# First full raw-Bass version of a relational graph-attention layer with residual layernorm: projection tables, two edge passes, and a finishing pass

A Trainium2 kernel in raw Bass, reviewed for correctness before it was run.

## The reference

~~~python
import numpy as np
import jax
import jax.numpy as jnp
def _softmax(x, axis=-1):
    return jax.nn.softmax(x, axis=axis)
def _gelu(x):
    return jax.nn.gelu(x, approximate=True)
def _silu(x):
    return jax.nn.silu(x)
def _sigmoid(x):
    return jax.nn.sigmoid(x)
def _layernorm(x, axis=-1, eps=1e-05):
    m = jnp.mean(x, axis=axis, keepdims=True)
    v = jnp.var(x, axis=axis, keepdims=True)
    return (x - m) / jnp.sqrt(v + eps)
def _scatter_add(tgt, idx, src, axis=0):
    return tgt.at[idx].add(src)
def _segment_sum(src, seg, n):
    return jax.ops.segment_sum(src, seg, n)
kernel_name = 'mk_gnn_resnorm_d1_gnn_r8_258065'
def setup_inputs(seed: int=0):
    np.random.seed(seed)
    _w = jnp.asarray
    def _rec_inputs():
        import jax
        import jax.numpy as jnp
        _gk = jax.random.key(seed)
        x = -0.0003713 + 1 * jax.random.normal(jax.random.fold_in(_gk, 1), (6250, 256), jnp.float32)
        src = jax.random.randint(jax.random.fold_in(_gk, 2), (100000,), 0, 6250, jnp.int32)
        dst = jax.random.randint(jax.random.fold_in(_gk, 3), (100000,), 0, 6250, jnp.int32)
        _o = jnp.argsort(dst, stable=True)
        src = src[_o]
        dst = dst[_o]
        edge_type_5 = jax.random.randint(jax.random.fold_in(_gk, 12), (100000,), 0, 5, jnp.int32)
        return (x, src, dst, edge_type_5)
    x, src, dst, edge_type_5 = _rec_inputs()
    def _L0_gnn_setup():
        import jax, jax.numpy as jnp
        import numpy as np
        N = 6250
        E = 100000
        IN = 256
        HEADS = 4
        OUT = 64
        R = 5
        HD = HEADS * OUT
        key = jax.random.key(seed)
        ks = jax.random.split(key, 10)
        x = jax.random.normal(ks[0], (N, IN), jnp.float32)
        src = jax.random.randint(ks[1], (E,), 0, N, jnp.int32)
        dst = jax.random.randint(ks[2], (E,), 0, N, jnp.int32)
        edge_index = jnp.stack([src, dst])
        edge_type = jax.random.randint(ks[3], (E,), 0, R, jnp.int32)
        wlim = float(np.sqrt(6.0 / (IN + HD)))
        blim = float(1.0 / np.sqrt(IN))
        Wq = jax.random.uniform(ks[4], (R, IN, HD), jnp.float32, -wlim, wlim)
        Wk = jax.random.uniform(ks[5], (R, IN, HD), jnp.float32, -wlim, wlim)
        Wv = jax.random.uniform(ks[6], (R, IN, HD), jnp.float32, -wlim, wlim)
        bq = jax.random.uniform(ks[7], (R, HD), jnp.float32, -blim, blim)
        bk = jax.random.uniform(ks[8], (R, HD), jnp.float32, -blim, blim)
        bv = jax.random.uniform(ks[9], (R, HD), jnp.float32, -blim, blim)
        bias = jnp.zeros((HD,), jnp.float32)
        return {'x': x, 'edge_index': edge_index, 'edge_type': edge_type, 'Wq': Wq, 'bq': bq, 'Wk': Wk, 'bk': bk, 'Wv': Wv, 'bv': bv, 'bias': bias}
    _L0_gnn_all = _L0_gnn_setup()
    _L0_gnn_in = {k: v for k, v in _L0_gnn_all.items() if k in ('Wq', 'bq', 'Wk', 'bk', 'Wv', 'bv', 'bias')}
    del _L0_gnn_all
    return {'x': x, 'src': src, 'dst': dst, 'edge_type_5': edge_type_5, 'L0_gnn_Wq': _L0_gnn_in['Wq'], 'L0_gnn_bq': _L0_gnn_in['bq'], 'L0_gnn_Wk': _L0_gnn_in['Wk'], 'L0_gnn_bk': _L0_gnn_in['bk'], 'L0_gnn_Wv': _L0_gnn_in['Wv'], 'L0_gnn_bv': _L0_gnn_in['bv'], 'L0_gnn_bias': _L0_gnn_in['bias']}
def reference(x, src, dst, edge_type_5, L0_gnn_Wq, L0_gnn_bq, L0_gnn_Wk, L0_gnn_bk, L0_gnn_Wv, L0_gnn_bv, L0_gnn_bias):
    import jax
    import jax.numpy as jnp
    def _L0_gnn_ref(x, edge_index, edge_type, Wq, bq, Wk, bk, Wv, bv, bias):
        import jax, jax.numpy as jnp
        import numpy as np
        N = 6250
        E = 100000
        IN = 256
        HEADS = 4
        OUT = 64
        R = 5
        HD = HEADS * OUT
        scale = OUT ** (-0.5)
        Q = (jnp.einsum('nc,rch->rnh', x, Wq) + bq[:, None, :]).reshape(R, N, HEADS, OUT)
        K = (jnp.einsum('nc,rch->rnh', x, Wk) + bk[:, None, :]).reshape(R, N, HEADS, OUT)
        V = (jnp.einsum('nc,rch->rnh', x, Wv) + bv[:, None, :]).reshape(R, N, HEADS, OUT)
        src, dst = (edge_index[0], edge_index[1])
        q_i = Q[edge_type, dst]
        k_j = K[edge_type, src]
        v_j = V[edge_type, src]
        score = jnp.sum(q_i * k_j, axis=-1) * scale
        seg = dst * R + edge_type
        m = jax.ops.segment_max(score, seg, num_segments=N * R)
        e = jnp.exp(score - m[seg])
        s = jax.ops.segment_sum(e, seg, num_segments=N * R)
        alpha = e / s[seg]
        out = jax.ops.segment_sum(v_j * alpha[..., None], dst, num_segments=N)
        return out.reshape(N, HD) + bias
    edge_index = jnp.stack([src, dst])
    x = _layernorm(x + _L0_gnn_ref(x, edge_index, edge_type_5, L0_gnn_Wq, L0_gnn_bq, L0_gnn_Wk, L0_gnn_bk, L0_gnn_Wv, L0_gnn_bv, L0_gnn_bias), axis=-1)
    return x
_drawn_inputs = setup_inputs
def setup_inputs(seed=0):
    import zlib
    import numpy as np
    out = dict(_drawn_inputs(seed))
    spreads = {'L0_gnn_bias': (0.0, 0.1)}
    factors = {'L0_gnn_bq': 3.653, 'L0_gnn_bk': 8.0}
    for name, (base, spread) in spreads.items():
        noise = np.random.default_rng([zlib.crc32(name.encode()), seed]).standard_normal(out[name].shape)
        drawn = base * np.exp(spread * noise) if base else spread * noise
        out[name] = jnp.asarray(drawn.astype(out[name].dtype))
    for name, factor in factors.items():
        out[name] = (out[name] * factor).astype(out[name].dtype)
    return out
~~~

## The kernel

A first version; none has passed the check yet.

The kernel projects every node through five relations' K, V and Q weights into DRAM tables. It then walks the sorted edges in 782 tiles of 128, once to form scores and running segment maxima and once to accumulate exponentials and weighted values into a sum table. A last pass divides by the segment sums, adds bias and residual, and normalises each row. All engines run hand-written loops ordered by semaphores, with double-buffered node tiles, four rotating projection banks and a trash-row scheme for duplicate segments inside a tile.

~~~python
from contextlib import ExitStack
import concourse.bass as bass
from concourse import mybir
P = 128
def gnn_kernel(nc, x, src, dst, etype, Wq, bq, Wk, bk, Wv, bv, bias, out):
    f32, i32 = mybir.dt.float32, mybir.dt.int32
    ALU, ACT, AX = mybir.AluOpType, mybir.ActivationFunctionType, mybir.AxisListType
    N, C = x.shape
    R = Wq.shape[0]
    H, D = 4, C // 4
    E = src.shape[0]
    T = -(-E // P)
    FULL = E // T
    REST = E - FULL * T
    KC = C // P
    SEG = N * R
    TRASH = SEG + 1
    ROWS = -(-(TRASH + P) // P) * P
    W = C + H
    NT = -(-N // P)
    LASTN = N - (NT - 1) * P
    UNITS = 3 * R
    CH = 2 * C
    NCH = -(-UNITS // 2)
    NB = 4
    BIG = 3.0e38
    EPS = 1e-5
    SCALE = float(D) ** -0.5
    k_tab = nc.dram_tensor("k_tab", (SEG, C), f32).ap()
    v_tab = nc.dram_tensor("v_tab", (SEG, C), f32).ap()
    q_tab = nc.dram_tensor("q_tab", (SEG, C), f32).ap()
    max_tab = nc.dram_tensor("max_tab", (ROWS, H), f32).ap()
    sum_tab = nc.dram_tensor("sum_tab", (ROWS, W), f32).ap()
    sum_rows = sum_tab[0:SEG, :].rearrange("(n r) w -> n (r w)", r=R)
    tabs = [t.rearrange("(n r) c -> n (r c)", r=R) for t in (k_tab, v_tab, q_tab)]
    ctx = ExitStack()
    with ctx:
        def sb(name, shape, dt=f32):
            return ctx.enter_context(nc.sbuf_tensor(name, shape, dt))
        def pb(name, shape, dt=f32):
            return ctx.enter_context(nc.psum_tensor(name, shape, dt))
        def sem(name):
            return ctx.enter_context(nc.semaphore(name))
        w_sb = sb("w_sb", [P, KC, UNITS, C])
        b_sb = sb("b_sb", [P, UNITS, C])
        bias_sb = sb("bias_sb", [P, C])
        x_sb = sb("x_sb", [P, 2, C])
        xT_sb = sb("xT_sb", [P, KC, P])
        stage = sb("stage", [P, 2, UNITS * C])
        ident = sb("ident", [P, P])
        before = sb("before", [P, P])
        trash = sb("trash", [P, 1])
        part_i = sb("part_i", [P, 1], i32)
        low = sb("low", [P, H])
        zero = sb("zero", [P, W])
        src_i = sb("src_i", [P, T], i32)
        dst_i = sb("dst_i", [P, T], i32)
        typ_i = sb("typ_i", [P, T], i32)
        typ_f = sb("typ_f", [P, T])
        tmp_f = sb("tmp_f", [P, T])
        seg_f = sb("seg_f", [P, T])
        ix_all = sb("ix_all", [P, T, 3], i32)
        scat_all = sb("scat_all", [P, T], i32)
        scores = sb("scores", [P, T, H])
        ix = sb("ix", [P, 4], i32)
        key = sb("key", [P, 1])
        kt = sb("kt", [P, C])
        qt = sb("qt", [P, C])
        prod = sb("prod", [P, C])
        eq = sb("eq", [P, P])
        pen = sb("pen", [P, P])
        junk = sb("junk", [P, P])
        dup = sb("dup", [P, 1])
        first = sb("first", [P, 1])
        scat_f = sb("scat_f", [P, 1])
        sc = sb("sc", [P, H])
        masked = sb("masked", [P, H, P])
        m_old = sb("m_old", [P, H])
        m_tile = sb("m_tile", [P, H])
        m_new = sb("m_new", [P, H])
        diff = sb("diff", [P, H])
        pay = sb("pay", [P, W])
        tot = sb("tot", [P, W])
        fin_in = sb("fin_in", [P, R, W])
        fin_x = sb("fin_x", [P, C])
        rden = sb("rden", [P, R, H])
        wnum = sb("wnum", [P, R, C])
        y = sb("y", [P, C])
        stats = sb("stats", [P, 6])
        mv = sb("mv", [P, 2])
        std = sb("std", [P, 1])
        eps_t = sb("eps_t", [P, 1])
        rstd = sb("rstd", [P, 1])
        o_sb = sb("o_sb", [P, C])
        xT_ps = pb("xT_ps", [P, KC * P])
        banks = [pb(f"proj_ps{i}", [P, CH]) for i in range(NB)]
        key_ps = pb("key_ps", [P, P])
        srow_ps = pb("srow_ps", [P, H, P])
        tot_ps = pb("tot_ps", [P, W])
        s_const = sem("s_const")
        s_pool = sem("s_pool")
        s_init = sem("s_init")
        s_w = sem("s_w")
        s_edges = sem("s_edges")
        s_x = [sem("s_x0"), sem("s_x1")]
        s_xT = sem("s_xT")
        s_xTc = sem("s_xTc")
        s_proj = sem("s_proj")
        s_bank = sem("s_bank")
        s_staged = sem("s_staged")
        s_tab = sem("s_tab")
        s_dve = sem("s_dve")
        s_ix = sem("s_ix")
        s_kt, s_qt, s_mt = sem("s_kt"), sem("s_qt"), sem("s_mt")
        s_key = sem("s_key")
        s_krow = sem("s_krow")
        s_sc = sem("s_sc")
        s_srow = sem("s_srow")
        s_mnew = sem("s_mnew")
        s_mout = sem("s_mout")
        s_chA = sem("s_chA")
        s_ixB = sem("s_ixB")
        s_vB, s_mB = sem("s_vB"), sem("s_mB")
        s_diff = sem("s_diff")
        s_exp = sem("s_exp")
        s_pay = sem("s_pay")
        s_tot = sem("s_tot")
        s_totc = sem("s_totc")
        s_add = sem("s_add")
        s_chB = sem("s_chB")
        s_fin, s_finx, s_var, s_std, s_o, s_out, s_chF = (sem("s_fin"), sem("s_finx"), sem("s_var"), sem("s_std"), sem("s_o"),
                                                  sem("s_out"), sem("s_chF"))
        class Chain:
            def __init__(self, eng, sem, base=0):
                self.eng, self.sem, self.base, self.n = eng, sem, base, 0
            def __call__(self, ins):
                self.n += 1
                ins.then_inc(self.sem, 1)
                self.eng.wait_ge(self.sem, self.base + self.n)
        def signal(eng, ins, sem, value):
            ins.then_inc(sem, 1)
            eng.wait_ge(sem, value)
        def settled(eng):
            eng.wait_ge(s_const, 1)
        block = ctx.enter_context(nc.Block())
        LA, LB, LF = 13, 2, 8
        @block.gpsimd
        def _(pool):
            c = Chain(pool, s_pool)
            c(nc.gpsimd.memset(ident[:], 0.0))
            c(nc.gpsimd.affine_select(out=ident[:], in_=ident[:], compare_op=ALU.not_equal, fill=1.0,
                                      base=0, pattern=[[-1, P]], channel_multiplier=1))
            c(nc.gpsimd.memset(before[:], 1.0))
            c(nc.gpsimd.affine_select(out=before[:], in_=before[:], compare_op=ALU.is_gt, fill=0.0,
                                      base=0, pattern=[[-1, P]], channel_multiplier=1))
            c(nc.gpsimd.iota(part_i[:], [[1, 1]], base=TRASH, channel_multiplier=1))
            nc.gpsimd.memset(eps_t[:], EPS).then_inc(s_const, 1)
            pool.wait_ge(s_tab, 16 * 3 * NT)
            with pool.Fori(0, T) as t:
                pool.wait_ge(s_ix, t + 1)
                settled(pool)
                pool.indirect_dma_start(kt[:], None, k_tab,
                                        bass.IndirectOffsetOnAxis(ap=ix[:, 0:1], axis=0)).then_inc(s_kt, 16)
                pool.indirect_dma_start(qt[:], None, q_tab,
                                        bass.IndirectOffsetOnAxis(ap=ix[:, 1:2], axis=0)).then_inc(s_qt, 16)
                pool.wait_ge(s_mout, 16 * (t + 1))
                settled(pool)
                pool.indirect_dma_start(m_old[:], None, max_tab,
                                        bass.IndirectOffsetOnAxis(ap=ix[:, 2:3], axis=0)).then_inc(s_mt, 16)
                pool.wait_ge(s_mnew, t + 1)
                settled(pool)
                pool.indirect_dma_start(max_tab, bass.IndirectOffsetOnAxis(ap=ix[:, 3:4], axis=0),
                                        m_new[:], None).then_inc(s_mout, 16)
            with pool.Fori(0, T) as t:
                pool.wait_ge(s_ixB, t + 1)
                settled(pool)
                pool.indirect_dma_start(kt[:], None, v_tab,
                                        bass.IndirectOffsetOnAxis(ap=ix[:, 0:1], axis=0)).then_inc(s_vB, 16)
                pool.wait_ge(s_mout, 16 * (T + 1))
                pool.indirect_dma_start(m_old[:], None, max_tab,
                                        bass.IndirectOffsetOnAxis(ap=ix[:, 2:3], axis=0)).then_inc(s_mB, 16)
                pool.wait_ge(s_totc, t + 1)
                settled(pool)
                pool.wait_ge(s_add, 16 * (t + 1))
                settled(pool)
                pool.indirect_dma_start(sum_tab, bass.IndirectOffsetOnAxis(ap=ix[:, 3:4], axis=0),
                                        tot[:], None, compute_op=ALU.add).then_inc(s_add, 16)
        @block.sync
        def _(sp):
            for j, w in enumerate((Wk, Wv, Wq)):
                for k in range(KC):
                    sp.dma_start(w_sb[:, k, j * R:(j + 1) * R, :],
                                 w[:, k * P:(k + 1) * P, :].rearrange("r p c -> p r c")).then_inc(s_w, 16)
            for j, b in enumerate((bk, bv, bq)):
                sp.dma_start(b_sb[:, j * R:(j + 1) * R, :].rearrange("p r c -> p (r c)"),
                             b.rearrange("(o r) c -> o (r c)", o=1).broadcast_to([P, R * C])).then_inc(s_w, 16)
            sp.dma_start(bias_sb[:], bias.rearrange("(o c) -> o c", o=1).broadcast_to([P, C])).then_inc(s_w, 16)
            sp.wait_ge(s_init, 3)
            for a, v in ((src_i, src), (dst_i, dst), (typ_i, etype)):
                sp.dma_start(a[0:FULL, :], v[0:FULL * T].rearrange("(p t) -> p t", t=T)).then_inc(s_edges, 16)
                sp.dma_start(a[FULL:FULL + 1, 0:REST],
                             v[FULL * T:E].rearrange("(p t) -> p t", p=1)).then_inc(s_edges, 16)
            def load(t, n, slot, wait):
                if wait is not None:
                    sp.wait_ge(s_xT, wait)
                sp.dma_start(x_sb[0:n, slot, :], x[bass.ds(t * P, n), :]).then_inc(s_x[slot], 16)
            def store(t, n, slot):
                sp.wait_ge(s_staged, t + 1)
                for j in range(3):
                    sp.dma_start(tabs[j][bass.ds(t * P, n), :],
                                 stage[0:n, slot, j * R * C:(j + 1) * R * C]).then_inc(s_tab, 16)
            load(0, P, 0, None)
            load(1, P, 1, None)
            with sp.Fori(0, NT // 2 - 1) as i:
                for u in range(2):
                    store(2 * i + u, P, u)
                    load(2 * i + u + 2, P, u, 2 * i + u + 1)
            store(NT - 3, P, 0)
            load(NT - 1, LASTN, 0, NT - 2)
            store(NT - 2, P, 1)
            store(NT - 1, LASTN, 0)
            G = ROWS // P
            sp.wait_ge(s_init, 5)
            sp.dma_start(max_tab.rearrange("(p g) h -> p g h", g=G),
                         low[:, None, :].broadcast_to([P, G, H])).then_inc(s_mout, 16)
            sp.dma_start(sum_tab.rearrange("(p g) w -> p g w", g=G),
                         zero[:, None, :].broadcast_to([P, G, W])).then_inc(s_add, 16)
            sp.wait_ge(s_add, 16 * (T + 1))
            def finish(t, n):
                sp.wait_ge(s_o, t + 1)
                sp.dma_start(fin_in[0:n, :, :].rearrange("p r w -> p (r w)"),
                             sum_rows[bass.ds(t * P, n), :]).then_inc(s_fin, 16)
                sp.dma_start(fin_x[0:n, :], x[bass.ds(t * P, n), :]).then_inc(s_finx, 16)
                sp.wait_ge(s_o, t + 2)
                sp.dma_start(out[bass.ds(t * P, n), :], o_sb[0:n, :]).then_inc(s_out, 16)
            with sp.Fori(0, NT - 1) as t:
                finish(t, P)
            finish(NT - 1, LASTN)
            sp.wait_ge(s_out, 16 * NT)
        @block.tensor
        def _(pe):
            pe.wait_ge(s_const, 1)
            pe.wait_ge(s_w, 16 * (3 * KC + 4))
            def project(t, n, slot, loads):
                pe.wait_ge(s_x[slot], loads)
                pe.wait_ge(s_xTc, t + 1)
                for k in range(KC):
                    last = nc.tensor.transpose(xT_ps[:, k * P:k * P + n], x_sb[0:n, slot, k * P:(k + 1) * P],
                                               ident[0:n, 0:n])
                last.then_inc(s_xT, 1)
                pe.wait_ge(s_xTc, t + 2)
                for c in range(NCH):
                    w = min(CH, UNITS * C - c * CH)
                    pe.wait_ge(s_bank, NCH * t + c + 1)
                    for k in range(KC):
                        last = nc.tensor.matmul(banks[c % NB][0:n, 0:w], xT_sb[:, k, 0:n],
                                                w_sb[:, k, :, :].rearrange("p u c -> p (u c)")[:, c * CH:c * CH + w],
                                                start=(k == 0), stop=(k == KC - 1))
                    last.then_inc(s_proj, 1)
            with pe.Fori(0, NT // 2) as i:
                for u in range(2):
                    project(2 * i + u, P, u, 16 * (i + 1))
            project(NT - 1, LASTN, 0, 16 * (NT // 2 + 1))
            with pe.Fori(0, T) as t:
                pe.wait_ge(s_key, t + 1)
                nc.tensor.transpose(key_ps[:], key[:, 0:1].broadcast_to([P, P]), ident[:]).then_inc(s_krow, 1)
                pe.wait_ge(s_sc, t + 1)
                for h in range(H):
                    last = nc.tensor.transpose(srow_ps[:, h, :], sc[:, h:h + 1].broadcast_to([P, P]), ident[:])
                last.then_inc(s_srow, 1)
            with pe.Fori(0, T) as t:
                pe.wait_ge(s_key, T + t + 1)
                nc.tensor.transpose(key_ps[:], key[:, 0:1].broadcast_to([P, P]), ident[:]).then_inc(s_krow, 1)
                pe.wait_ge(s_pay, t + 1)
                nc.tensor.matmul(tot_ps[:], eq[:], pay[:], start=True, stop=True).then_inc(s_tot, 1)
        @block.scalar
        def _(act):
            act.wait_ge(s_init, 5)
            def copy_xT(t, n):
                act.wait_ge(s_xT, t + 1)
                act.wait_ge(s_proj, NCH * t + NCH)
                nc.scalar.copy(xT_sb[:, :, 0:n], xT_ps[:, :].rearrange("p (k n) -> p k n", n=P)[:, :, 0:n]
                               ).then_inc(s_xTc, 1)
            with act.Fori(0, NT - 1) as t:
                copy_xT(t, P)
            copy_xT(NT - 1, LASTN)
            with act.Fori(0, T) as t:
                act.wait_ge(s_diff, t + 1)
                nc.scalar.activation(pay[:, C:W], diff[:], ACT.Exp).then_inc(s_exp, 1)
            with act.Fori(0, NT) as t:
                act.wait_ge(s_var, t + 1)
                nc.scalar.activation(std[:], mv[:, 1:2], ACT.Sqrt, bias=eps_t[:]).then_inc(s_std, 1)
        @block.vector
        def _(dve):
            nc.vector.memset(src_i[:], 0).then_inc(s_init, 1)
            nc.vector.memset(dst_i[:], N).then_inc(s_init, 1)
            nc.vector.memset(typ_i[:], 0).then_inc(s_init, 1)
            nc.vector.memset(low[:], -BIG).then_inc(s_init, 1)
            nc.vector.memset(zero[:], 0.0).then_inc(s_init, 1)
            nc.vector.memset(stage[:, 0, 0:1], 0.0).then_inc(s_bank, NB)
            nc.vector.memset(xT_sb[:, 0, 0:1], 0.0).then_inc(s_xTc, 1)
            nc.vector.memset(stage[:, 0, 1:2], 0.0).then_inc(s_proj, NCH)
            nc.vector.memset(mv[:], 0.0).then_inc(s_o, 1)
            nc.vector.memset(fin_in[:], 0.0)
            dve.wait_ge(s_const, 1)
            dve.wait_ge(s_w, 16 * (3 * KC + 4))
            def stage_tile(t, n, slot, stored):
                if stored is not None:
                    dve.wait_ge(s_tab, stored)
                for c in range(NCH):
                    w = min(CH, UNITS * C - c * CH)
                    dve.wait_ge(s_proj, NCH * t + NCH + c + 1)
                    last = nc.vector.tensor_tensor(stage[0:n, slot, c * CH:c * CH + w], banks[c % NB][0:n, 0:w],
                                                   b_sb[0:n, :, :].rearrange("p u c -> p (u c)")[:, c * CH:c * CH + w],
                                                   ALU.add)
                    last.then_inc(s_bank, 1)
            stage_tile(0, P, 0, None)
            stage_tile(1, P, 1, None)
            with dve.Fori(1, NT // 2) as i:
                for u in range(2):
                    stage_tile(2 * i + u, P, u, 48 * (2 * i + u - 1))
            stage_tile(NT - 1, LASTN, 0, 48 * (NT - 2))
            dve.wait_ge(s_edges, 16 * 6)
            c = Chain(dve, s_dve)
            c(nc.vector.tensor_copy(typ_f[:], typ_i[:]))
            c(nc.vector.tensor_copy(tmp_f[:], src_i[:]))
            c(nc.vector.scalar_tensor_tensor(out=tmp_f[:], in0=tmp_f[:], scalar=float(R), in1=typ_f[:],
                                             op0=ALU.mult, op1=ALU.add))
            c(nc.vector.tensor_copy(ix_all[:, :, 0], tmp_f[:]))
            c(nc.vector.tensor_copy(tmp_f[:], dst_i[:]))
            c(nc.vector.scalar_tensor_tensor(out=seg_f[:], in0=tmp_f[:], scalar=float(R), in1=typ_f[:],
                                             op0=ALU.mult, op1=ALU.add))
            c(nc.vector.tensor_scalar(tmp_f[:], seg_f[:], float(SEG - 1), None, ALU.min))
            c(nc.vector.tensor_copy(ix_all[:, :, 1], tmp_f[:]))
            c(nc.vector.tensor_copy(ix_all[:, :, 2], seg_f[:]))
            c(nc.vector.tensor_copy(trash[:], part_i[:]))
            def equal(c, t, turn):
                signal(dve, nc.vector.tensor_copy(key[:], seg_f[:, bass.ds(t, 1)]), s_key, turn + t + 1)
                dve.wait_ge(s_krow, turn + t + 1)
                c(nc.vector.tensor_scalar(eq[:], key_ps[:], key[:, 0:1], None, ALU.is_equal))
            with dve.Fori(0, T) as t:
                c = Chain(dve, s_chA, t * LA)
                signal(dve, nc.vector.tensor_copy(ix[:, 0:3], ix_all[:, bass.ds(t, 1), :].rearrange("p o c -> p (o c)")), s_ix, t + 1)
                equal(c, t, 0)
                c(nc.vector.tensor_tensor(junk[:], eq[:], before[:], ALU.mult))
                c(nc.vector.tensor_reduce(dup[:], junk[:], AX.X, ALU.max))
                c(nc.vector.tensor_tensor(first[:], trash[:], key[:], ALU.subtract))
                c(nc.vector.scalar_tensor_tensor(out=scat_f[:], in0=first[:], scalar=dup[:, 0:1], in1=key[:],
                                                 op0=ALU.mult, op1=ALU.add))
                c(nc.vector.tensor_copy(ix[:, 3:4], scat_f[:]))
                c(nc.vector.tensor_copy(scat_all[:, bass.ds(t, 1)], scat_f[:]))
                dve.wait_ge(s_kt, 16 * (t + 1))
                dve.wait_ge(s_qt, 16 * (t + 1))
                c(nc.vector.tensor_tensor(prod[:], kt[:], qt[:], ALU.mult))
                c(nc.vector.tensor_reduce(sc[:], prod[:].rearrange("p (h d) -> p h d", h=H), AX.X, ALU.add))
                c(nc.vector.tensor_scalar(sc[:], sc[:], SCALE, None, ALU.mult))
                signal(dve, nc.vector.tensor_copy(scores[:, bass.ds(t, 1), :].rearrange("p o h -> p (o h)"), sc[:]), s_sc, t + 1)
                c(nc.vector.tensor_scalar(pen[:], eq[:], 1.0, BIG, ALU.subtract, ALU.mult))
                dve.wait_ge(s_srow, t + 1)
                c(nc.vector.tensor_tensor(masked[:], srow_ps[:], pen[:, None, :].broadcast_to([P, H, P]), ALU.add))
                c(nc.vector.tensor_reduce(m_tile[:], masked[:], AX.X, ALU.max))
                dve.wait_ge(s_mt, 16 * (t + 1))
                signal(dve, nc.vector.tensor_tensor(m_new[:], m_tile[:], m_old[:], ALU.max), s_mnew, t + 1)
                dve.wait_ge(s_mout, 16 * (t + 2))
                assert c.n == LA, c.n
            with dve.Fori(0, T) as t:
                c = Chain(dve, s_chB, t * LB)
                c(nc.vector.tensor_copy(ix[:, 0:3], ix_all[:, bass.ds(t, 1), :].rearrange("p o c -> p (o c)")))
                signal(dve, nc.vector.tensor_copy(ix[:, 3:4], scat_all[:, bass.ds(t, 1)]), s_ixB, t + 1)
                equal(c, t, T)
                dve.wait_ge(s_mB, 16 * (t + 1))
                signal(dve, nc.vector.tensor_tensor(diff[:], scores[:, bass.ds(t, 1), :].rearrange("p o h -> p (o h)"),
                                          m_old[:], ALU.subtract), s_diff, t + 1)
                dve.wait_ge(s_exp, t + 1)
                dve.wait_ge(s_vB, 16 * (t + 1))
                signal(dve, nc.vector.tensor_tensor(pay[:, 0:C].rearrange("p (h d) -> p h d", h=H),
                                          kt[:].rearrange("p (h d) -> p h d", h=H),
                                          pay[:, C:W].unsqueeze(2).broadcast_to([P, H, D]), ALU.mult), s_pay, t + 1)
                dve.wait_ge(s_tot, t + 1)
                signal(dve, nc.vector.tensor_copy(tot[:], tot_ps[:]), s_totc, t + 1)
                dve.wait_ge(s_add, 16 * (t + 2))
                assert c.n == LB, c.n
            def finish(t, n):
                c = Chain(dve, s_chF, t * LF)
                dve.wait_ge(s_fin, 16 * (t + 1))
                dve.wait_ge(s_finx, 16 * (t + 1))
                c(nc.vector.tensor_scalar(rden[0:n], fin_in[0:n, :, C:W], 1e-30, None, ALU.max))
                c(nc.vector.reciprocal(rden[0:n], rden[0:n]))
                for r in range(R):
                    last = nc.vector.tensor_tensor(wnum[0:n, r, :].rearrange("p (h d) -> p h d", h=H),
                                                   fin_in[0:n, r, 0:C].rearrange("p (h d) -> p h d", h=H),
                                                   rden[0:n, r, :].unsqueeze(2).broadcast_to([n, H, D]), ALU.mult)
                c(last)
                c(nc.vector.tensor_reduce(y[0:n, :], wnum[0:n].rearrange("p r c -> p c r"), AX.X, ALU.add))
                c(nc.vector.tensor_tensor(y[0:n, :], y[0:n, :], bias_sb[0:n, :], ALU.add))
                c(nc.vector.tensor_tensor(y[0:n, :], y[0:n, :], fin_x[0:n, :], ALU.add))
                c(nc.vector.bn_stats(stats[0:n, :], y[0:n, :]))
                settled(dve)
                signal(dve, nc.vector.bn_aggr(mv[0:n, :], stats[0:n, :]), s_var, t + 1)
                dve.wait_ge(s_std, t + 1)
                c(nc.vector.reciprocal(rstd[0:n], std[0:n]))
                signal(dve, nc.vector.tensor_scalar(o_sb[0:n, :], y[0:n, :], mv[0:n, 0:1], rstd[0:n, 0:1],
                                          ALU.subtract, ALU.mult), s_o, t + 2)
                assert c.n == LF, c.n
            with dve.Fori(0, NT - 1) as t:
                finish(t, P)
            finish(NT - 1, LASTN)
_INS = ["x", "src", "dst", "edge_type_5", "L0_gnn_Wq", "L0_gnn_bq", "L0_gnn_Wk", "L0_gnn_bk", "L0_gnn_Wv",
        "L0_gnn_bv", "L0_gnn_bias"]
def build(shapes):
    import concourse.bacc as bacc
    nc = bacc.Bacc("TRN2", target_bir_lowering=False, num_devices=1)
    args = [nc.dram_tensor(f"in_{n}", s, mybir.dt.from_np(d), kind="ExternalInput").ap() for n, s, d in shapes]
    out = nc.dram_tensor("out_0", shapes[0][1], mybir.dt.float32, kind="ExternalOutput").ap()
    gnn_kernel(nc, *args, out)
    return nc
def kernel(**inputs):
    import numpy as np
    from concourse.bass_utils import run_bass_kernel_spmd as run
    arrays = {f"in_{n}": np.ascontiguousarray(inputs[n]) for n in _INS}
    nc = build([(n, arrays[f"in_{n}"].shape, arrays[f"in_{n}"].dtype) for n in _INS])
    return run(nc, [arrays], core_ids=[0]).results[0]["out_0"]
~~~

## The check

The check is the build for the chip, then a run in the instruction-level simulator with its race detector on. The run must end, and the outputs must be finite and agree with the reference within bounds. The ways it can end:

A. it passes
B. a data race: two accesses to the same memory (SBUF, PSUM or DRAM) that nothing orders, a PSUM bank conflict among them
C. a semaphore race: a wait that different increments can meet, or an increment or clear that is not ordered with a wait and can change what the wait sees
D. deadlock or hang: instructions wait on each other for ever, whether the build finds the cycle, the simulator stops, or the run times out
E. NaN or inf turns up in an output or on the way
F. wrong values: finite, but they differ from the reference by more than the check allows
G. a read of memory that was never written or still holds another tile's data, or an access out of bounds
H. the build refuses the kernel: no space, an operand or instruction that the hardware rules do not allow, or a check of the builder such as low-precision accumulation
I. the chip stops the program with an error

## The review, before the run

Constants: T=782, FULL=127, REST=686, SEG=31250, ROWS=31488, W=260, NT=49, LASTN=106, UNITS=15, NCH=8, NB=4.

**Projection phase, traced first because all later work waits on it**

- `x_sb`: each slot has its own load semaphore. A reload waits for `s_xT`, so the transpose has read the slot. Safe.
- `xT_ps` and `xT_sb`: PE waits `s_xTc >= t+1` before transposing and `t+2` before multiplying. ACT waits `s_xT >= t+1` and `s_proj >= 8t+8`, which means all matmuls of tile t-1 are done. Safe.
- The seeds (`s_xTc` +1, `s_proj` +8, `s_bank` +4) cannot be confused with real increments. PE's first `s_proj` increment needs ACT's first copy, and that copy needs the +8.
- Projection banks: PE waits `s_bank >= 8t+c+1`. With the seed of 4, this means the chunk four places earlier has been staged. DVE waits `s_proj >= 8t+8+c+1`. Safe.
- The `stage` seed memsets are ordered before the staging writes through `s_bank` and `s_proj`.
- `s_w` receives 10 DMAs (160) and `s_edges` receives 6 (96). Both waits ask for the full total.

**`stage` to the tables (least trusted)**

SP's `store` opens with `sp.wait_ge(s_staged, t + 1)`. The producer should be DVE's `stage_tile`. Its loop ends in `last.then_inc(s_bank, 1)`, and nothing follows it.

Searching every block, `s_staged` appears only at its creation and in that wait. No `then_inc`, `signal` or `Chain` names it. It stays at 0 while the first store asks for 1.

Followed through the engines:
- SP issues the weights, biases, edges, `load(0)` and `load(1)`. It then enters its loop and stops in `store(0, ...)`. Neither `load(2)` nor any table DMA is issued.
- PE finishes tiles 0 and 1, then waits on `s_x[0] >= 32`, which stays at 16.
- ACT waits for `s_xT >= 3`.
- DVE stages tiles 0 and 1, then waits on `s_tab >= 48`, which stays at 0.
- Pool waits on `s_tab >= 16*3*NT` = 2352.

All five engines are blocked, and none can raise `s_staged`. No timing avoids this.

**Places behind that point**

- `s_tab` counts three DMAs per tile. With the missing signal restored, the partial wait `48*(2*i+u-1)` could be met partly by the next tile's DMAs. The Trainium skill's DMA page warns of exactly this for DMAs that share a semaphore. It is a latent semaphore race, unreachable here because no store is issued.
- `memset(fin_in[:])` carries no increment of its own. SP's later DMA into `fin_in` is ordered only indirectly. Also unreachable.
- Edge-loop counts agree: LA=13, LB=2 and LF=8 match the chained calls. `s_mout` and `s_add` each have one seed DMA and then one per tile.
- Padding edges use dst=N, giving segment 31250. Trash rows run from 31251 to 31378, below ROWS. Q indices are clamped to SEG-1.
- Duplicates in a tile: `before` keeps the lower-numbered partitions, so one row per key scatters to its true segment. The others go to distinct trash rows.
- Numerics: the maximum is finite (-3e38 seed), the denominator is clamped at 1e-30, and indices stay far below 2^24.

**Build**

- SBUF comes to roughly 150 KiB per partition.
- PSUM needs eight banks if each tensor is padded to a bank, which just fits.
- Projection matmuls are at most 512 fp32 columns, and no DVE instruction takes two PSUM inputs.
- Compute increments of 4 and 8 are unusual against the skill overview's rule of one per compute increment. This leaves a small chance of a refusal.

Before the stall, no unordered access turned up in tiles 0 and 1, so the hang should be the first failure.

Chances: A 1%, B 3%, C 3%, D 86%, E 1%, F 1%, G 1%, H 4%, I 0%.

Forecast: D

## The result

The version deadlocked.

~~~text
DeadlockException: Deadlock detected!
simulate(): machine quiescent with 5 timeline(s) still parked — deadlock:
  core 0 I-67: parked on SemWait { wait: SyncWait { sync_type: semaphore, id: 112, ant_name: Some("s_tab"), wait_mode: sem_ge_imm, wait_value: Some(2352), wait_reg: None }, receive_overhead_ns: 8 }
  core 0 I-900: parked on SemWait { wait: SyncWait { sync_type: semaphore, id: 111, ant_name: Some("s_staged"), wait_mode: sem_ge_reg, wait_value: None, wait_reg: Some("SP_tmp_150") }, receive_overhead_ns: 0 }
  core 0 I-908: parked on SemWait { wait: SyncWait { sync_type: semaphore, id: 105, ant_name: Some("s_x0"), wait_mode: sem_ge_reg, wait_value: None, wait_reg: Some("PE_tmp_255") }, receive_overhead_ns: 12 }
  core 0 I-914: parked on SemWait { wait: SyncWait { sync_type: semaphore, id: 107, ant_name: Some("s_xT"), wait_mode: sem_ge_reg, wait_value: None, wait_reg: Some("Activation_tmp_429") }, receive_overhead_ns: 4 }
  core 0 I-918: parked on SemWait { wait: SyncWait { sync_type: semaphore, id: 112, ant_name: Some("s_tab"), wait_mode: sem_ge_reg, wait_value: None, wait_reg: Some("DVE_tmp_520") }, receive_overhead_ns: 11 }
  The program has branches, so an instruction said to be still to come may never run.
  Core 0: SP is stuck at I-900 (FusedRegOps, just before kernel.py:210): s_staged (Sem111) is 0 and must be >= 1. Nothing found on this core adds to it.
  Core 0: DVE is stuck at I-918 (FusedRegOps, just before kernel.py:313): s_tab (Sem112) is 0 and must be >= 48. SP I-159 (DMACopy, kernel.py:210) would add 16, but comes 1 instruction after I-900, where SP is stuck; 14 more instructions would add to it.
  Core 0: PL is stuck at I-67 (RegisterMove, just after kernel.py:157): s_tab (Sem112) is 0 and must be >= 2352. SP I-159 (DMACopy, kernel.py:210) would add 16, but comes 1 instruction after I-900, where SP is stuck; 14 more instructions would add to it.
  Core 0: PE is stuck at I-908 (FusedRegOps, just before kernel.py:248): s_x0 (Sem105) is 16 and must be >= 32. SP I-171 (DMACopy, kernel.py:206) would add 16, but comes 5 instructions after I-900, where SP is stuck; 1 more instruction would add to it.
  Core 0: ACT is stuck at I-914 (FusedRegOps, just before kernel.py:282): s_xT (Sem107) is 2 and must be >= 3. PE I-264 (Matmult, kernel.py:248) adds 1 on each pass of its loop, and PE is stuck in that loop at I-908; 2 more instructions would add to it.
~~~

## The repair

A later version passed the same check. Against the failing version:

~~~diff
--- before.py
+++ after.py
@@ -15,7 +15,8 @@
     KC = C // P
     SEG = N * R
     TRASH = SEG + 1
-    ROWS = -(-(TRASH + P) // P) * P
+    ROWS = -(-(TRASH + P) // (6 * P)) * 6 * P
+    FILLS = 6
     W = C + H
     NT = -(-N // P)
     LASTN = N - (NT - 1) * P
@@ -51,8 +52,8 @@
         before = sb("before", [P, P])
         trash = sb("trash", [P, 1])
         part_i = sb("part_i", [P, 1], i32)
-        low = sb("low", [P, H])
-        zero = sb("zero", [P, W])
+        low = sb("low", [P, ROWS // P * H])
+        zero = sb("zero", [P, ROWS // P // FILLS * W])
         src_i = sb("src_i", [P, T], i32)
         dst_i = sb("dst_i", [P, T], i32)
         typ_i = sb("typ_i", [P, T], i32)
@@ -107,8 +108,7 @@
         s_xTc = sem("s_xTc")
         s_proj = sem("s_proj")
         s_bank = sem("s_bank")
-        s_staged = sem("s_staged")
-        s_tab = sem("s_tab")
+        s_tab = [sem("s_tab0"), sem("s_tab1")]
         s_dve = sem("s_dve")
         s_ix = sem("s_ix")
         s_kt, s_qt, s_mt = sem("s_kt"), sem("s_qt"), sem("s_mt")
@@ -133,15 +133,18 @@
         class Chain:
             def __init__(self, eng, sem, base=0):
                 self.eng, self.sem, self.base, self.n = eng, sem, base, 0
-            def __call__(self, ins):
+            def __call__(self, ins, apart=False):
                 self.n += 1
                 ins.then_inc(self.sem, 1)
                 self.eng.wait_ge(self.sem, self.base + self.n)
+                if apart:
+                    self.eng.nop(nofuse=True)
         def signal(eng, ins, sem, value):
             ins.then_inc(sem, 1)
             eng.wait_ge(sem, value)
-        def settled(eng):
-            eng.wait_ge(s_const, 1)
+        def wait_apart(eng, sem, value):
+            eng.wait_ge(sem, value)
+            eng.nop(nofuse=True)
         block = ctx.enter_context(nc.Block())
         LA, LB, LF = 13, 2, 8
         @block.gpsimd
@@ -155,34 +158,34 @@
                                       base=0, pattern=[[-1, P]], channel_multiplier=1))
             c(nc.gpsimd.iota(part_i[:], [[1, 1]], base=TRASH, channel_multiplier=1))
             nc.gpsimd.memset(eps_t[:], EPS).then_inc(s_const, 1)
-            pool.wait_ge(s_tab, 16 * 3 * NT)
+            pool.wait_ge(s_init, 5)
+            pool.dma_start(max_tab.rearrange("(p g) h -> p (g h)", p=P), low[:]).then_inc(s_mout, 16)
+            for f in range(FILLS):
+                pool.dma_start(sum_tab.rearrange("(p f g) w -> p f (g w)", p=P, f=FILLS)[:, f, :],
+                               zero[:]).then_inc(s_add, 16)
+            pool.wait_ge(s_tab[0], 48 * (NT // 2 + 1))
+            pool.wait_ge(s_tab[1], 48 * (NT // 2))
             with pool.Fori(0, T) as t:
-                pool.wait_ge(s_ix, t + 1)
-                settled(pool)
+                wait_apart(pool, s_ix, t + 1)
                 pool.indirect_dma_start(kt[:], None, k_tab,
                                         bass.IndirectOffsetOnAxis(ap=ix[:, 0:1], axis=0)).then_inc(s_kt, 16)
                 pool.indirect_dma_start(qt[:], None, q_tab,
                                         bass.IndirectOffsetOnAxis(ap=ix[:, 1:2], axis=0)).then_inc(s_qt, 16)
-                pool.wait_ge(s_mout, 16 * (t + 1))
-                settled(pool)
+                wait_apart(pool, s_mout, 16 * (t + 1))
                 pool.indirect_dma_start(m_old[:], None, max_tab,
                                         bass.IndirectOffsetOnAxis(ap=ix[:, 2:3], axis=0)).then_inc(s_mt, 16)
-                pool.wait_ge(s_mnew, t + 1)
-                settled(pool)
+                wait_apart(pool, s_mnew, t + 1)
                 pool.indirect_dma_start(max_tab, bass.IndirectOffsetOnAxis(ap=ix[:, 3:4], axis=0),
                                         m_new[:], None).then_inc(s_mout, 16)
             with pool.Fori(0, T) as t:
-                pool.wait_ge(s_ixB, t + 1)
-                settled(pool)
+                wait_apart(pool, s_ixB, t + 1)
                 pool.indirect_dma_start(kt[:], None, v_tab,
                                         bass.IndirectOffsetOnAxis(ap=ix[:, 0:1], axis=0)).then_inc(s_vB, 16)
                 pool.wait_ge(s_mout, 16 * (T + 1))
                 pool.indirect_dma_start(m_old[:], None, max_tab,
                                         bass.IndirectOffsetOnAxis(ap=ix[:, 2:3], axis=0)).then_inc(s_mB, 16)
-                pool.wait_ge(s_totc, t + 1)
-                settled(pool)
-                pool.wait_ge(s_add, 16 * (t + 1))
-                settled(pool)
+                wait_apart(pool, s_totc, t + 1)
+                wait_apart(pool, s_add, 16 * (t + FILLS))
                 pool.indirect_dma_start(sum_tab, bass.IndirectOffsetOnAxis(ap=ix[:, 3:4], axis=0),
                                         tot[:], None, compute_op=ALU.add).then_inc(s_add, 16)
         @block.sync
@@ -205,10 +208,10 @@
                     sp.wait_ge(s_xT, wait)
                 sp.dma_start(x_sb[0:n, slot, :], x[bass.ds(t * P, n), :]).then_inc(s_x[slot], 16)
             def store(t, n, slot):
-                sp.wait_ge(s_staged, t + 1)
+                sp.wait_ge(s_bank, NB + NCH * (t + 1))
                 for j in range(3):
                     sp.dma_start(tabs[j][bass.ds(t * P, n), :],
-                                 stage[0:n, slot, j * R * C:(j + 1) * R * C]).then_inc(s_tab, 16)
+                                 stage[0:n, slot, j * R * C:(j + 1) * R * C]).then_inc(s_tab[slot], 16)
             load(0, P, 0, None)
             load(1, P, 1, None)
             with sp.Fori(0, NT // 2 - 1) as i:
@@ -219,13 +222,7 @@
             load(NT - 1, LASTN, 0, NT - 2)
             store(NT - 2, P, 1)
             store(NT - 1, LASTN, 0)
-            G = ROWS // P
-            sp.wait_ge(s_init, 5)
-            sp.dma_start(max_tab.rearrange("(p g) h -> p g h", g=G),
-                         low[:, None, :].broadcast_to([P, G, H])).then_inc(s_mout, 16)
-            sp.dma_start(sum_tab.rearrange("(p g) w -> p g w", g=G),
-                         zero[:, None, :].broadcast_to([P, G, W])).then_inc(s_add, 16)
-            sp.wait_ge(s_add, 16 * (T + 1))
+            sp.wait_ge(s_add, 16 * (T + FILLS))
             def finish(t, n):
                 sp.wait_ge(s_o, t + 1)
                 sp.dma_start(fin_in[0:n, :, :].rearrange("p r w -> p (r w)"),
@@ -233,10 +230,10 @@
                 sp.dma_start(fin_x[0:n, :], x[bass.ds(t * P, n), :]).then_inc(s_finx, 16)
                 sp.wait_ge(s_o, t + 2)
                 sp.dma_start(out[bass.ds(t * P, n), :], o_sb[0:n, :]).then_inc(s_out, 16)
+                sp.wait_ge(s_out, 16 * (t + 1))
             with sp.Fori(0, NT - 1) as t:
                 finish(t, P)
             finish(NT - 1, LASTN)
-            sp.wait_ge(s_out, 16 * NT)
         @block.tensor
         def _(pe):
             pe.wait_ge(s_const, 1)
@@ -306,7 +303,7 @@
             dve.wait_ge(s_w, 16 * (3 * KC + 4))
             def stage_tile(t, n, slot, stored):
                 if stored is not None:
-                    dve.wait_ge(s_tab, stored)
+                    dve.wait_ge(s_tab[slot], stored)
                 for c in range(NCH):
                     w = min(CH, UNITS * C - c * CH)
                     dve.wait_ge(s_proj, NCH * t + NCH + c + 1)
@@ -318,8 +315,8 @@
             stage_tile(1, P, 1, None)
             with dve.Fori(1, NT // 2) as i:
                 for u in range(2):
-                    stage_tile(2 * i + u, P, u, 48 * (2 * i + u - 1))
-            stage_tile(NT - 1, LASTN, 0, 48 * (NT - 2))
+                    stage_tile(2 * i + u, P, u, 48 * i)
+            stage_tile(NT - 1, LASTN, 0, 48 * (NT // 2))
             dve.wait_ge(s_edges, 16 * 6)
             c = Chain(dve, s_dve)
             c(nc.vector.tensor_copy(typ_f[:], typ_i[:]))
@@ -378,7 +375,7 @@
                                           pay[:, C:W].unsqueeze(2).broadcast_to([P, H, D]), ALU.mult), s_pay, t + 1)
                 dve.wait_ge(s_tot, t + 1)
                 signal(dve, nc.vector.tensor_copy(tot[:], tot_ps[:]), s_totc, t + 1)
-                dve.wait_ge(s_add, 16 * (t + 2))
+                dve.wait_ge(s_add, 16 * (t + FILLS + 1))
                 assert c.n == LB, c.n
             def finish(t, n):
                 c = Chain(dve, s_chF, t * LF)
@@ -394,8 +391,7 @@
                 c(nc.vector.tensor_reduce(y[0:n, :], wnum[0:n].rearrange("p r c -> p c r"), AX.X, ALU.add))
                 c(nc.vector.tensor_tensor(y[0:n, :], y[0:n, :], bias_sb[0:n, :], ALU.add))
                 c(nc.vector.tensor_tensor(y[0:n, :], y[0:n, :], fin_x[0:n, :], ALU.add))
-                c(nc.vector.bn_stats(stats[0:n, :], y[0:n, :]))
-                settled(dve)
+                c(nc.vector.bn_stats(stats[0:n, :], y[0:n, :]), apart=True)
                 signal(dve, nc.vector.bn_aggr(mv[0:n, :], stats[0:n, :]), s_var, t + 1)
                 dve.wait_ge(s_std, t + 1)
                 c(nc.vector.reciprocal(rstd[0:n], std[0:n]))
~~~

## Why

**The fault.** `store` on the sync engine begins with `sp.wait_ge(s_staged, t + 1)`. The semaphore is created by `s_staged = sem("s_staged")`, and no `then_inc`, `signal` or `Chain` in any block names it. The work it should report is DVE's `stage_tile`, whose only increment is `last.then_inc(s_bank, 1)`.

The tool says the same: "s_staged (Sem111) is 0 and must be >= 1. Nothing found on this core adds to it." A required value of 1 means `t = 0`, the first `store` in SP's first loop trip.

**How the other four engines stop.** This is not a ring of engines. SP is the root, and the rest wait on work that SP or its dependants never reach.

- SP issues `load(0, P, 0, None)` and `load(1, P, 1, None)`, then reaches the `s_staged` wait. The table DMAs come after that wait, and so does the reload of slot 0.
- DVE runs `stage_tile(0, P, 0, None)` and `stage_tile(1, P, 1, None)`, which wait for no store. The next call waits for `48 * (2 * i + u - 1)`; with `i = 1, u = 0` that is 48. `s_tab` is 0, and the first DMA that would raise it comes 1 instruction after SP's stuck wait.
- PE projects tiles 0 and 1, then waits for `16 * (i + 1)` with `i = 1`, which is 32. `s_x0` holds 16 from the single slot-0 load. The load that would raise it comes 5 instructions after SP's wait.
- ACT waits for `s_xT >= t + 1` with `t = 2`, which is 3. PE has added 2.
- Pool finishes its constants and waits for `16 * 3 * NT` = 2352 on `s_tab`.

These are the five parked waits in the message.

**The repair.** The new first line of `store`, `sp.wait_ge(s_bank, NB + NCH * (t + 1))`, removes the deadlock; the declaration of `s_staged` goes with it. `s_bank` is seeded with `NB` = 4, and DVE adds 1 for each staged chunk, 8 per tile. The value 12 therefore means that tile 0's last chunk is staged, and 20 means the same for tile 1. SP now waits for the event it needs, so this is a cure and does not merely quiet the check.

**Changes that are not part of this fault.**

- `s_tab` becomes one semaphore per slot, with waits of `48 * i`. In the old count, tile 2i+u-1's stores could help meet a wait meant for tile 2i+u-2's. Pool's two waits, 1200 and 1152, add up to the same 2352.
- `sp.wait_ge(s_out, 16 * (t + 1))` inside `finish` closes another opening. Before it, DVE could write `o_sb` for the last tile while the previous output DMA was still reading it.
- The table fills move to Pool and read full-size sources, in six parts for `sum_tab`. The `s_add` waits shift to `FILLS`. `ROWS` stays 31488 under both formulas.
- `settled` is replaced by `wait_apart` and by `apart=True`, which issue a `nop`. The run never reached a `settled` call.

**What stays open.** Changing only the `s_staged` wait was not run. The failing run stopped before any table store, so it does not show which of the other changes the check would have demanded.

## On a chip

A chip would hang too: a wait on a semaphore that nothing raises cannot be met, and the other four engines stop behind it. This rests on the code and on the Trainium skill's page on debugging hangs, which lists unsatisfiable semaphore waits as a cause and the execute timeout as the symptom; the kernel was not run on a chip.

## The review in hindsight

The review was right, and the deciding step was a plain search: "`s_staged` appears only at its creation and in that wait." It then worked out each engine's next wait, and all five values match the message: 1, 32, 3, 48 and 2352.

It also named the shared `s_tab` count as a latent semaphore race, which the run never reached, and the repair splits that semaphore by slot.

Another flaw lies behind the stall. The review's list of places there omits `o_sb`. In the failing `finish` on SP, the output DMA adds to `s_out`, but only `sp.wait_ge(s_out, 16 * NT)` after the last tile reads it. The last tile's loads are issued without waiting for that DMA, and DVE can then overwrite `o_sb`. The repair's per-trip wait on `s_out` orders the two. This did not affect the result, since the run never reached the finishing pass.

## What to carry to other kernels

In hand-synchronised code, list every semaphore with its increments and its waits, and begin with any that has waits but no increment. When many engines are parked, look for the one whose missing increment has no source at all; the others may only be waiting behind it. When a buffer has several slots filled or drained by DMA, give each slot its own completion semaphore, because a shared count can be met in part by a later transfer.
